# A change to a kernel

A Trainium2 kernel in raw Bass. Each change is traced through the code before it is run; then its result is given, and at the end why.

## The kernel

This version passes the check below. Parts that the changes do not touch are left out, as marked.

~~~python
from contextlib import ExitStack
import numpy as np
import concourse.bass as bass
from concourse import mybir
F32 = mybir.dt.float32
BF16 = mybir.dt.bfloat16
I32 = mybir.dt.int32
U32 = mybir.dt.uint32
ALU = mybir.AluOpType
ACT = mybir.ActivationFunctionType
AX = mybir.AxisListType
P = 128
EPS = 1e-5
MASKED = -1e30
ROUND = 1.5 * 2.0 ** 23
def decoder_layer(nc, x, ids, ctx_t, qkv_t, wo, gamma_beta, gate_t, w13_t, w2_lo_t, w2_hi_t, out):
    T, D = x.shape
    KD = D // P
    NT = T // P
    B = ids.shape[0]
    TB = NT // B
    S = T // B
    E2 = ctx_t.shape[2]
    VOCAB = 12500
    PER_EXPERT = VOCAB // E2
    E3 = gate_t.shape[2]
    TOPK = 2
    F3 = w13_t.shape[3] // 2
    F3R = F3 - P
    HALVES = 2
    BH = B // HALVES
    NT2H = T // P // HALVES + E2 - 1
    NT2 = HALVES * NT2H
    NT3 = TOPK * T // P + E3 - 1
    LOOP = 8
    FIRST = 6
    assert KD == 2 and TB == 2 and D == 256 and P < F3 <= 2 * P
    with ExitStack() as stack:
        def sb(name, shape, dt=F32):
            return stack.enter_context(nc.sbuf_tensor(name, shape, dt))
        def sem(name):
            return stack.enter_context(nc.semaphore(name))
        h2_dram = [nc.dram_tensor(f"h2_rows{h}", [T // HALVES, D], F32).ap() for h in range(HALVES)]
        y2_dram = nc.dram_tensor("y2_rows", [T + NT2 * P, D], F32).ap()
        h3_dram = nc.dram_tensor("h3_rows", [T, D], F32).ap()
        y3_dram = nc.dram_tensor("y3_rows", [TOPK * T + NT3 * P, D], F32).ap()
        bank = [stack.enter_context(nc.psum_tensor(f"bank{i}", [P, 512], F32)) for i in range(8)]
        ident = sb("ident", [P, P])
        ident_bf = sb("ident_bf", [P, P], BF16)
        causal_bf = sb("causal_bf", [P, S], BF16)
# ... lines 51 to 54 left out
        iota_part = sb("iota_part", [P, 1])
        iota_col = sb("iota_col", [P, TOPK * NT])
        pow_half = sb("pow_half", [P, TB])
        qkv_sb = sb("qkv_sb", [P, 3, KD, D])
        wo_sb = sb("wo_sb", [P, KD, D])
        gb_sb = sb("gb_sb", [P, 2, KD])
        qk_sb = sb("qk_sb", [P, KD, D])
        vo_sb = sb("vo_sb", [P, KD, D])
        ctx_sb = sb("ctx_sb", [P, KD, E2, D])
        gate_sb = sb("gate_sb", [P, KD, E3])
        w13_sb = sb("w13_sb", [P, KD, E3, 2 * F3])
        w2a_sb = sb("w2a_sb", [P, E3, D])
        w2b_sb = sb("w2b_sb", [F3R, E3, D])
        x_sb = sb("x_sb", [P, NT, D])
        h1_sb = sb("h1_sb", [P, NT, D])
        xn_sb = sb("xn_sb", [P, NT, D])
        xh_sb = sb("xh_sb", [P, NT, D])
        x1_sb = sb("x1_sb", [P, NT, D])
        h2_sb = xn_sb
        x2_sb = x_sb
        h3_sb = h1_sb
        y2_sb = xh_sb
        y3_sb = sb("y3_sb", [P, TOPK, NT, D])
        out_sb = x1_sb
        NORMS = 4
        stats = sb("stats", [P, NORMS, NT, 6])
        meanvar = sb("meanvar", [P, NORMS, NT, 2])
        vareps = sb("vareps", [P, NORMS, NT])
        rstd = sb("rstd", [P, NORMS, NT])
        shift = sb("shift", [P, B])
        xnT_sb = sb("xnT_sb", [P, 2, KD, S])
        pT_sb = sb("pT_sb", [P, 2, KD, S])
        vv_sb = sb("vv_sb", [P, 2, TB, D])
        prob_sb = sb("prob_sb", [P, 2, TB, S])
        probT_sb = sb("probT_sb", [P, 2, 3, P])
        negmax = sb("negmax", [P, NT])
        rowsum = sb("rowsum", [P, NT])
        rowinv = sb("rowinv", [P, NT])
        class Routing:
            def __init__(self, tag, E, C, tiles):
# ... lines 95 to 115 left out
                self.dest = sb(f"{tag}_dest", [P, tiles], I32)
                self.src = sb(f"{tag}_src", [P, tiles], I32)
                self.past = sb(f"{tag}_past", [P, tiles, E])
                self.tile_f = sb(f"{tag}_tile_f", [P, tiles])
# ... lines 120 to 132 left out
        ntile_offset = sb("ntile_offset", [P, HALVES * E2])
        R3 = Routing("r3", E3, TOPK * NT, NT3)
        R2.psum, R2.psum_table = bank[7], bank[7][:, 64:64 + 3 * NT2]
        R2.rows, R3.rows = T // HALVES, T
        R3.psum, R3.psum_table = bank[4], bank[5][:, 0:3 * NT3]
        ids_sb = sb("ids_sb", [NT, P], I32)
        ids_f = sb("ids_f", [NT, P])
        top_val = sb("top_val", [P, NT, 8])
        top_idx = sb("top_idx", [P, NT, 8], U32)
        gap = sb("gap", [P, NT])
        top_w = sb("top_w", [P, TOPK, NT])
        h3T_sb = sb("h3T_sb", [P, 2, KD, P])
        rows_in = sb("rows_in", [P, 4, D])
        rowsT = sb("rowsT", [P, 2, KD, P])
        silu_sb = sb("silu_sb", [P, 2, D])
        prod_sb = sb("prod_sb", [P, 2, D])
        prodT = sb("prodT", [P, 2, 2, P])
        rows_out = sb("rows_out", [P, 4, D])
        s_ids = sem("s_ids")
        s_x = [sem(f"s_x_in{b}") for b in range(B)]
        s_wattn = sem("s_wattn")
        s_wv = sem("s_wv")
        s_wo = sem("s_wo")
        s_gb = sem("s_gb")
        s_ctx = sem("s_ctx")
        s_gate = sem("s_gate")
        s_w13 = sem("s_w13")
        s_w2a = sem("s_w2a")
        s_w2b = sem("s_w2b")
        s_fill = sem("s_fill")
        s_ident = sem("s_ident")
        s_const = sem("s_const")
        s_qk = sem("s_qk")
        s_vo = sem("s_vo")
        s_qk_sb = sem("s_qk_sb")
        s_vo_sb = sem("s_vo_sb")
        s_stat = [sem(f"s_stat{n}") for n in range(NORMS)]
        s_mv = [sem(f"s_mv{n}") for n in range(NORMS)]
        s_var = [sem(f"s_var{n}") for n in range(NORMS)]
        s_rstd = [sem(f"s_rstd{n}") for n in range(NORMS)]
        s_norm = [sem(f"s_norm{n}") for n in range(NORMS)]
        s_xh = sem("s_xh")
# ... lines 175 to 206 left out
        s_out = sem("s_out")
        class ExpertBlock:
            def __init__(self, tag, routing, first_w, first_n, width, second_w, src, dst):
                self.routing, self.tiles = routing, routing.tiles
                self.first_w, self.first_n, self.width = first_w, first_n, width
                self.second_w, self.src, self.dst = second_w, src, dst
                self.s_in = [sem(f"{tag}_in{m}") for m in range(4)]
                self.s_rowsT = sem(f"{tag}_rowsT")
                self.s_rowsT_sb = sem(f"{tag}_rowsT_sb")
                self.s_first = sem(f"{tag}_first")
                self.s_silu = sem(f"{tag}_silu")
                self.s_prod = sem(f"{tag}_prod")
                self.s_prodT = sem(f"{tag}_prodT")
                self.s_prodT_sb = sem(f"{tag}_prodT_sb")
                self.s_rest_sb = sem(f"{tag}_rest_sb")
                self.s_second = sem(f"{tag}_second")
                self.s_y = sem(f"{tag}_y")
                self.s_done = [sem(f"{tag}_done{m}") for m in range(4)]
            def scattered(self, eng, tiles):
                for m in range(4):
                    eng.wait_ge(self.s_done[m], 16 * len(range(m, tiles, 4)))
        X2 = ExpertBlock("x2", R2, ctx_sb, D, D, [ctx_sb[:, k] for k in range(KD)], h2_dram, y2_dram)
        X3 = ExpertBlock("x3", R3, w13_sb, 2 * F3, F3, [w2a_sb, w2b_sb], [h3_dram], y3_dram)
        def pipeline(eng, tiles, step, turn=lambda: None):
            def at(i):
                step(i, i % 4, i // 4, i)
            turns = (tiles - 1 - FIRST) // LOOP
            if turns < 2:
                turns = 0
            for i in range(FIRST):
                at(i)
            if turns:
                with nc.Fori(0, turns, engines=(eng.engine,), hint_back_edge=True) as n:
                    turn()
                    for u in range(FIRST, FIRST + LOOP):
                        step(n * LOOP + u, u % 4, n * (LOOP // 4) + u // 4, None)
            turn()
            for i in range(FIRST + LOOP * turns, tiles + 2):
                at(i)
        block = stack.enter_context(nc.Block())
        @block.sync
        def _(sp):
            rows = x.rearrange("(c p) d -> p c d", p=P)
            for b in range(B):
                sp.dma_start(x_sb[:, b * TB:(b + 1) * TB, :], rows[:, b * TB:(b + 1) * TB, :]).then_inc(s_x[b], 16)
            sp.dma_start(ctx_sb[:, :, :, :], ctx_t).then_inc(s_ctx, 16)
            sp.dma_start(gate_sb[:, :, :], gate_t).then_inc(s_gate, 16)
            sp.dma_start(w13_sb[:, :, :, :], w13_t).then_inc(s_w13, 16)
            sp.dma_start(w2a_sb[:, :, :], w2_lo_t).then_inc(s_w2a, 16)
            sp.dma_start(w2b_sb[:, :, :], w2_hi_t).then_inc(s_w2b, 16)
            h3_rows = h3_dram.rearrange("(c p) d -> p c d", p=P)
            for b in range(B):
                sp.wait_ge(s_norm[2], TB * (b + 1))
                h2_rows = h2_dram[b // BH].rearrange("(c p) d -> p c d", p=P)
                sp.dma_start(h2_rows[:, b % BH * TB:(b % BH + 1) * TB, :], h2_sb[:, b * TB:(b + 1) * TB, :]).then_inc(s_h2_out[b], 16)
            y2_rows = y2_dram[0:T, :].rearrange("(c p) d -> p c d", p=P)
            for b in range(B):
                if b % BH == 0:
                    X2.scattered(sp, NT2H * (b // BH + 1))
                sp.dma_start(y2_sb[:, b * TB:(b + 1) * TB, :], y2_rows[:, b * TB:(b + 1) * TB, :]).then_inc(s_y2_in[b], 16)
            for b in range(B):
                sp.wait_ge(s_norm[3], b + 1)
                sp.wait_ge(s_norm3_act, b + 1)
                sp.dma_start(h3_rows[:, b * TB:(b + 1) * TB, :], h3_sb[:, b * TB:(b + 1) * TB, :]).then_inc(s_h3_out, 16)
            X3.scattered(sp, NT3)
            y3_rows = y3_dram[0:TOPK * T, :].rearrange("(k c p) d -> p k c d", k=TOPK, p=P)
            for b in range(B):
                for k in range(TOPK):
                    sp.dma_start(y3_sb[:, k, b * TB:(b + 1) * TB, :], y3_rows[:, k, b * TB:(b + 1) * TB, :]).then_inc(s_y3_in[b], 16)
            out_rows = out.rearrange("(c p) d -> p c d", p=P)
            for b in range(B):
                sp.wait_ge(s_sum, TB * (b + 1))
                sp.dma_start(out_rows[:, b * TB:(b + 1) * TB, :], out_sb[:, b * TB:(b + 1) * TB, :]).then_inc(s_out, 16)
            sp.wait_ge(s_out, 16 * B)
        @block.gpsimd
        def _(pool):
            pool.memset(ident[:, :], 0.0).then_inc(s_fill, 1)
            pool.memset(pow_half[:, :], -0.5).then_inc(s_fill, 1)
            pool.wait_ge(s_fill, 1)
            pool.affine_select(out=ident[:, :], in_=ident[:, :], compare_op=ALU.not_equal, fill=1.0, base=0,
                               pattern=[[-1, P]], channel_multiplier=1).then_inc(s_ident, 1)
            pool.memset(causal_bf[:, :], 0.0).then_inc(s_fill, 1)
            pool.memset(before_bf[:, :], 1.0).then_inc(s_fill, 1)
            pool.memset(ones_bf[:, :], 1.0).then_inc(s_fill, 1)
            pool.wait_ge(s_ident, 1)
            pool.tensor_copy(ident_bf[:, :], ident[:, :]).then_inc(s_const, 1)
            pool.wait_ge(s_fill, 5)
            pool.affine_select(out=causal_bf[:, :], in_=causal_bf[:, :], compare_op=ALU.is_ge, fill=MASKED, base=S - P,
                               pattern=[[-1, S]], channel_multiplier=1).then_inc(s_const, 1)
            pool.affine_select(out=before_bf[:, :], in_=before_bf[:, :], compare_op=ALU.is_gt, fill=0.0, base=0,
                               pattern=[[1, P]], channel_multiplier=-1).then_inc(s_const, 1)
            pool.iota(iota_slot[:, :], pattern=[[1, P]], base=0, channel_multiplier=0,
                      allow_small_or_imprecise_dtypes=True).then_inc(s_const, 1)
            pool.iota(iota_part[:, :], pattern=[[0, 1]], base=0, channel_multiplier=1,
                      allow_small_or_imprecise_dtypes=True).then_inc(s_const, 1)
            pool.iota(iota_col[:, :], pattern=[[1, TOPK * NT]], base=0, channel_multiplier=0,
                      allow_small_or_imprecise_dtypes=True).then_inc(s_const, 1)
            pool.iota(iota_bf[:, :], pattern=[[1, P]], base=0, channel_multiplier=0,
                      allow_small_or_imprecise_dtypes=True).then_inc(s_const, 1)
            for R in (R2, R3):
                pool.iota(R.spare[:, :], pattern=[[P, R.tiles]], base=R.C * P, channel_multiplier=1,
                          allow_small_or_imprecise_dtypes=True).then_inc(s_const, 1)
            def inverse_root(n, b):
                pool.wait_ge(s_var[n], b + 1)
                pool.tensor_tensor(rstd[:, n, b * TB:(b + 1) * TB], vareps[:, n, b * TB:(b + 1) * TB], pow_half[:, :],
                                   ALU.pow).then_inc(s_rstd[n], 1)
            def residual(b):
                pool.wait_ge(s_norm[0], TB * (b + 1))
                pool.tensor_tensor(xh_sb[:, b * TB:(b + 1) * TB, :], x_sb[:, b * TB:(b + 1) * TB, :],
                                   h1_sb[:, b * TB:(b + 1) * TB, :], ALU.add).then_inc(s_xh, 1)
            def half_ready(j):
                if j % NT2H == 0:
                    for b in range(BH):
                        pool.wait_ge(s_h2_out[j // NT2H * BH + b], 16)
            def route_by_slot(blk, start, ready=None, between=lambda j: None):
                def gather(j):
                    if ready is not None:
                        ready(j)
                    if j >= 4:
                        pool.wait_ge(blk.s_rowsT, j - 3)
                    pool.indirect_dma_start(
                        out=rows_in[:, j % 4, :], out_offset=None, in_=blk.src[j * len(blk.src) // blk.tiles],
                        in_offset=bass.IndirectOffsetOnAxis(ap=blk.routing.src[:, j:j + 1].bitcast(U32), axis=0),
                    ).then_inc(blk.s_in[j % 4], 16)
                def scatter(j):
                    pool.wait_ge(blk.s_y, j + 1)
                    pool.indirect_dma_start(
                        out=blk.dst, in_=rows_out[:, j % 4, :], in_offset=None,
                        out_offset=bass.IndirectOffsetOnAxis(ap=blk.routing.dest[:, j:j + 1].bitcast(U32), axis=0),
                    ).then_inc(blk.s_done[j % 4], 16)
                if start:
                    for j in range(4):
                        gather(j)
                    return
                LAG = 3
                for j in range(blk.tiles + LAG):
                    if j + 4 < blk.tiles:
                        gather(j + 4)
                    if j >= LAG:
                        scatter(j - LAG)
                    between(j - LAG)
# ... lines 348 to 356 left out
            for b in range(B):
                if b >= 1:
                    inverse_root(2, b - 1)
                if b + 3 < B:
                    inverse_root(0, b + 3)
                    inverse_root(1, b + 3)
                    residual(b + 3)
            pool.wait_ge(R2.s_ready, 1)
            route_by_slot(X2, True, half_ready)
            inverse_root(2, B - 1)
            def first_half_roots(j):
                if NT2 - 3 <= j < NT2 - 3 + BH:
                    inverse_root(3, j - (NT2 - 3))
            route_by_slot(X2, False, half_ready, first_half_roots)
            for b in range(BH, B):
                inverse_root(3, b)
            pool.wait_ge(s_h3_out, 16 * B)
            pool.wait_ge(R3.s_ready, 1)
            route_by_slot(X3, True)
            route_by_slot(X3, False)
        @block.vector
        def _(dve):
            for R in (R2, R3):
                dve.memset(R.carry[:, :], 1.0).then_inc(R.s_init, 1)
                dve.memset(R.goes_on[:, :, :], 1.0).then_inc(R.s_init, 1)
            dve.memset(half_first[:, :], 0.0).then_inc(R2.s_init, 1)
            dve.memset(half_offset[:, :], 0.0).then_inc(R2.s_init, 1)
            dve.memset(half_counted[:, :], 0.0).then_inc(R2.s_init, 1)
            dve.memset(half_last[:, :], float(E2 - 1)).then_inc(R2.s_init, 1)
            for R in (R2, R3):
                dve.wait_ge(R.s_init, 2)
                dve.memset(R.goes_on[:, :, 0:1], 0.0).then_inc(R.s_init, 1)
# ... lines 389 to 393 left out
            dve.memset(half_last[:, NT2H:NT2], float(2 * E2 - 1)).then_inc(R2.s_init, 1)
            def moments(n, src, b):
                ts = range(b * TB, (b + 1) * TB)
                for t in ts:
                    dve.bn_stats(stats[:, n, t, :], src[:, t, :]).then_inc(s_stat[n], 1)
                for t in ts:
                    dve.wait_ge(s_stat[n], t + 1)
                    dve.bn_aggr(meanvar[:, n, t, :], stats[:, n, t, :]).then_inc(s_mv[n], 1)
                dve.wait_ge(s_mv[n], TB * (b + 1))
                dve.tensor_scalar(vareps[:, n, b * TB:(b + 1) * TB], meanvar[:, n, b * TB:(b + 1) * TB, 1], EPS, None,
                                  ALU.add).then_inc(s_var[n], 1)
            def normalise(n, dst, src, b):
                dve.wait_ge(s_rstd[n], b + 1)
                for t in range(b * TB, (b + 1) * TB):
                    dve.tensor_scalar(dst[:, t, :], src[:, t, :], meanvar[:, n, t, 0:1], rstd[:, n, t:t + 1],
                                      ALU.subtract, ALU.mult).then_inc(s_norm[n], 1)
            def norm_a(b):
                dve.wait_ge(s_x[b], 16)
                moments(0, x_sb, b)
            def norm_b(b):
                normalise(0, h1_sb, x_sb, b)
                dve.wait_ge(s_norm[0], TB * (b + 1))
                moments(1, h1_sb, b)
            def norm_c(b):
                normalise(1, xn_sb, h1_sb, b)
            def row_max(b):
                for i in range(TB):
                    t = b * TB + i
                    dve.wait_ge(s_score, t + 1)
                    dve.tensor_reduce(negmax[:, t:t + 1], bank[3 + i][:, 0:(i + 1) * P], AX.X, ALU.max,
                                      negate=True).then_inc(s_max, 1)
            def prob_transposed(b):
                dve.wait_ge(s_probT, b + 1)
                if b >= 2:
                    dve.wait_ge(s_attn, b - 1)
                dve.tensor_copy(probT_sb[:, b % 2, :, :], bank[5][:, 0:3 * P]).then_inc(s_probT_sb, 1)
                dve.wait_ge(s_exp, TB * (b + 1))
                dve.reciprocal(rowinv[:, b * TB:(b + 1) * TB], rowsum[:, b * TB:(b + 1) * TB]).then_inc(s_inv, 1)
            def attention_out(b):
                dve.wait_ge(s_attn, b + 1)
                dve.wait_ge(s_inv, b + 1)
                dve.wait_ge(s_xh, b + 1)
                for i in range(TB):
                    t = b * TB + i
                    dve.scalar_tensor_tensor(out=x1_sb[:, t, :], in0=bank[6][:, i * D:(i + 1) * D],
                                             scalar=rowinv[:, t:t + 1], in1=xh_sb[:, t, :], op0=ALU.mult,
                                             op1=ALU.add).then_inc(s_x1, 1)
                dve.wait_ge(s_x1, TB * (b + 1))
                moments(2, x1_sb, b)
            def token_experts():
                dve.wait_ge(s_idsT, 1)
                dve.wait_ge(R2.s_init, 12)
                for e in range(1, E2):
                    if e > 1:
                        dve.wait_ge(R2.s_step, e - 1)
                    dve.scalar_tensor_tensor(out=R2.expert[:, :], in0=bank[7][:, 0:NT], scalar=float(e * PER_EXPERT),
                                             in1=half_first[:, :] if e == 1 else R2.expert[:, :],
                                             op0=ALU.is_ge, op1=ALU.add).then_inc(R2.s_step, 1)
                dve.wait_ge(R2.s_step, E2 - 1)
            class Steps:
                def __init__(self, R, done):
                    self.R, self.n = R, done
                def step(self, ins):
                    self.n += 1
                    ins.then_inc(self.R.s_step, 1)
                def join(self):
                    dve.wait_ge(self.R.s_step, self.n)
            def slot_onehot(R):
                E, C = R.E, R.C
                dve.tensor_tensor(R.onehot[:, :, :], iota_slot[:, 0:E].rearrange("p (e o) -> p e o", o=1).to_broadcast([P, E, C]),
                                  R.expert[:, :].rearrange("p (o c) -> p o c", o=1).to_broadcast([P, E, C]),
                                  ALU.is_equal).then_inc(R.s_onehot, 1)
            def slot_ranks(R, done):
                own = Steps(R, done)
                step, join = own.step, own.join
                E, C, NTL = R.E, R.C, R.tiles
# ... lines 470 to 510 left out
            def slot_rows(R, done):
                own = Steps(R, done)
                step, join = own.step, own.join
                C, NTL = R.C, R.tiles
# ... lines 515 to 517 left out
                step(dve.tensor_tensor(R.at_tile[:, :, 2, :],
                                       iota_slot[:, 0:NTL].rearrange("p (o j) -> p o j", o=1).to_broadcast([P, C, NTL]),
                                       R.tile_of[:, :].rearrange("p (c o) -> p c o", o=1).to_broadcast([P, C, NTL]),
                                       ALU.is_equal))
                step(dve.scalar_tensor_tensor(out=R.row_of[:, :], in0=R.tile_of[:, :], scalar=float(-P), in1=R.slot[:, :],
# ... lines 523 to 525 left out
                step(dve.tensor_tensor(R.at_tile[:, :, 1, :], R.at_tile[:, :, 2, :],
                                       iota_col[:, 0:C].rearrange("p (c o) -> p c o", o=1).to_broadcast([P, C, NTL]),
                                       ALU.mult))
                for c in range(C):
# ... lines 530 to 532 left out
            def slot_tables(R, done):
# ... lines 534 to 544 left out
                join()
                dve.tensor_scalar(R.src[:, :], R.dest[:, :], R.rows - 1, None, ALU.bitwise_and).then_inc(R.s_ready, 1)
            def expert_vector(blk, after=lambda i: None):
                factor0 = blk.first_n - blk.width
                def step(i, m, q, known):
                    def rows_transposed(j, mj):
                        dve.wait_ge(blk.s_rowsT, j + 1)
                        if known is None or known >= 1:
                            dve.wait_ge(blk.s_first, j - 1)
                        dve.tensor_copy(rowsT[:, mj % 2, :, :], bank[mj % 2][:, 0:D]).then_inc(blk.s_rowsT_sb, 1)
                    if known == 0:
                        dve.wait_ge(blk.s_rowsT, 1)
                        dve.tensor_copy(rowsT[:, 0, :, :], bank[0][:, 0:D]).then_inc(blk.s_rowsT_sb, 1)
                    if known is None or known + 1 < blk.tiles:
                        rows_transposed(i + 1, m + 1)
                    if blk is X3 and (known is None or 2 <= known):
                        dve.wait_ge(blk.s_prodT, i - 1)
                        if known is None or known >= 4:
                            dve.wait_ge(blk.s_second, i - 3)
                        dve.tensor_copy(prodT[0:F3R, m % 2, 1, :], bank[m % 2][0:F3R, D:D + P]).then_inc(blk.s_rest_sb, 1)
                    if known is None or known < blk.tiles:
                        dve.wait_ge(blk.s_silu, i + 1)
                        if known is None or known >= 2:
                            dve.wait_ge(blk.s_prodT, i - 1)
                        dve.tensor_tensor(prod_sb[:, m % 2, 0:blk.width], silu_sb[:, m % 2, 0:blk.width],
                                          bank[2 + m % 2][:, factor0:factor0 + blk.width], ALU.mult).then_inc(blk.s_prod, 1)
                    after(known)
                pipeline(dve, blk.tiles, step)
            norm_a(0)
            norm_a(1)
            norm_b(0)
            dve.wait_ge(s_ids, 16)
            dve.tensor_copy(ids_f[:, :], ids_sb[:, :]).then_inc(s_idsf, 1)
            norm_a(2)
            norm_b(1)
            norm_c(0)
            token_experts()
            dve.wait_ge(s_const, 9)
            slot_onehot(R2)
# ... lines 584 to 604 left out
            def second_residual(b):
                dve.wait_ge(s_y2_in[b], 16)
                dve.tensor_tensor(x2_sb[:, b * TB:(b + 1) * TB, :], x1_sb[:, b * TB:(b + 1) * TB, :],
                                  y2_sb[:, b * TB:(b + 1) * TB, :], ALU.add).then_inc(s_x2, 1)
                dve.wait_ge(s_x2, b + 1)
                moments(3, x2_sb, b)
            def second_norm(b):
                t = b * TB
                dve.wait_ge(s_rstd[3], b + 1)
                dve.scalar_tensor_tensor(out=shift[:, b:b + 1], in0=meanvar[:, 3, t + 1, 0:1], scalar=-1.0,
                                         in1=rstd[:, 3, t + 1:t + 2], op0=ALU.mult, op1=ALU.mult).then_inc(s_shift, 1)
                dve.tensor_scalar(h3_sb[:, t, :], x2_sb[:, t, :], meanvar[:, 3, t, 0:1], rstd[:, 3, t:t + 1],
                                  ALU.subtract, ALU.mult).then_inc(s_norm[3], 1)
            def best_two(t):
                dve.wait_ge(s_logit, t + 1)
                lg = bank[2 + t % 2][:, 0:E3]
                dve.max(top_val[:, t, :], lg).then_inc(s_max8, 1)
                dve.wait_ge(s_max8, t + 1)
                dve.max_index(top_idx[:, t, :], top_val[:, t, :], lg).then_inc(s_idx8, 1)
            def first_half(i):
                n = i - (NT2 - 2)
                if 0 <= n < BH:
                    second_residual(n)
                if BH <= n < 2 * BH:
                    second_norm(n - BH)
# ... lines 630 to 638 left out
            dve.wait_ge(s_idx8, NT)
            dve.tensor_copy(R3.expert[:, :].rearrange("p (k t) -> p t k", k=TOPK), top_idx[:, :, 0:TOPK]).then_inc(R3.s_step, 1)
            dve.tensor_tensor(gap[:, :], top_val[:, :, 0], top_val[:, :, 1], ALU.subtract).then_inc(s_gap, 1)
            dve.wait_ge(R3.s_init, 3)
            dve.wait_ge(R3.s_step, 1)
            slot_onehot(R3)
            slot_tables(R3, slot_rows(R3, slot_ranks(R3, 1)))
# ... lines 646 to 659 left out
        def _(act):
# ... lines 661 to 665 left out
            act.wait_ge(s_qk, 1)
            act.activation(qk_sb[:, :, :], bank[3][:, :], ACT.Copy).then_inc(s_qk_sb, 1)
            def xn_transposed(b):
                act.wait_ge(s_xnT, b + 1)
                if b == 0:
                    act.wait_ge(s_gb, 16)
                if b >= 2:
                    act.wait_ge(s_score, TB * (b - 1))
                for k in range(KD):
                    act.activation(xnT_sb[:, b % 2, k, :], bank[0][:, k * S:(k + 1) * S], ACT.Identity,
                                   bias=gb_sb[:, 1, k:k + 1], scale=gb_sb[:, 0, k:k + 1]).then_inc(s_xnT_sb, 1)
            def projected_keys(b):
                act.wait_ge(s_pT, b + 1)
                if b >= 2:
                    act.wait_ge(s_score, TB * (b - 1))
                act.activation(pT_sb[:, b % 2, :, :], bank[1][:, :], ACT.Copy, scale=float(D) ** -0.5).then_inc(s_pT_sb, 1)
            def projected_values(b):
                act.wait_ge(s_vv, b + 1)
                if b >= 2:
                    act.wait_ge(s_attn, b - 1)
                act.activation(vv_sb[:, b % 2, :, :], bank[2][:, :], ACT.Copy).then_inc(s_vv_sb, 1)
            def exponentials(b):
                for i in range(TB):
                    t = b * TB + i
                    act.wait_ge(s_max, t + 1)
                    if b >= 2 and i == 0:
                        act.wait_ge(s_probT, b - 1)
                    act.activation(prob_sb[:, b % 2, i, 0:(i + 1) * P], bank[3 + i][:, 0:(i + 1) * P],
                                   ACT.Exp, bias=negmax[:, t:t + 1], accum_out=rowsum[:, t:t + 1]).then_inc(s_exp, 1)
            xn_transposed(0)
            act.wait_ge(s_vo, 1)
            act.activation(vo_sb[:, :, :], bank[4][:, :], ACT.Copy).then_inc(s_vo_sb, 1)
            projected_keys(0)
            xn_transposed(1)
# ... lines 700 to 707 left out
            def expert_scalar(blk):
                def step(i, m, q, known):
                    if known is None or known >= 2:
                        act.wait_ge(blk.s_prodT, i - 1)
                        if known is None or known >= 4:
                            act.wait_ge(blk.s_second, i - 3)
                        n = D if blk is X2 else P
                        act.activation(prodT[:, m % 2, 0:n // P, :], bank[4 + m % 2][:, 0:n], ACT.Copy).then_inc(blk.s_prodT_sb, 1)
                    if known is None or known < blk.tiles:
                        act.wait_ge(blk.s_first, i + 1)
                        if known is None or known >= 2:
                            act.wait_ge(blk.s_prod, i - 1)
                        act.activation(silu_sb[:, m % 2, 0:blk.width], bank[2 + m % 2][:, 0:blk.width], ACT.Silu).then_inc(blk.s_silu, 1)
                    if known is None or known >= 2:
                        act.wait_ge(blk.s_second, i - 1)
                        if known is None or known >= 6:
                            act.wait_ge(blk.s_done[(m + 2) % 4], (q - (1 if m < 2 else 0)) * 16)
                        act.activation(rows_out[:, (m + 2) % 4, :], bank[6 + m % 2][:, 0:D], ACT.Copy).then_inc(blk.s_y, 1)
                pipeline(act, blk.tiles, step)
            expert_scalar(X2)
            for t in range(NT):
                if t % TB == 0:
                    b = t // TB
                    act.wait_ge(s_shift, b + 1)
                    act.activation(h3_sb[:, t + 1, :], x2_sb[:, t + 1, :], ACT.Identity, bias=shift[:, b:b + 1],
                                   scale=rstd[:, 3, t + 1:t + 2]).then_inc(s_norm3_act, 1)
                act.wait_ge(s_h3T, t + 1)
                if t >= 2:
                    act.wait_ge(s_logit, t - 1)
                act.activation(h3T_sb[:, t % 2, :, :], bank[t % 2][:, 0:D], ACT.Copy).then_inc(s_h3T_sb, 1)
            act.wait_ge(s_gap, 1)
            for k in range(TOPK):
                act.activation(top_w[:, k, :], gap[:, :], ACT.Sigmoid, scale=1.0 - 2.0 * k).then_inc(s_topw, 1)
            expert_scalar(X3)
        @block.tensor
        def _(pe):
            def product(dst, lhs, rhs, signal=None):
                for k, (a, c) in enumerate(zip(lhs, rhs)):
                    ins = pe.matmul(dst, a, c, start=(k == 0), stop=(k == len(lhs) - 1))
                if signal is not None:
                    ins.then_inc(signal, 1)
            def cols(a, k):
                return a[:, k * P:(k + 1) * P]
            pe.wait_ge(s_wattn, 16)
            for i in range(KD):
                product(bank[3][:, i * D:(i + 1) * D], [cols(qkv_sb[:, 0, k, :], i) for k in range(KD)],
                        [qkv_sb[:, 1, k, :] for k in range(KD)], s_qk if i == KD - 1 else None)
            def value_output_weights():
                pe.wait_ge(s_wv, 16)
                pe.wait_ge(s_wo, 16)
                for i in range(KD):
                    product(bank[4][:, i * D:(i + 1) * D], [cols(qkv_sb[:, 2, k, :], i) for k in range(KD)],
                            [wo_sb[:, k, :] for k in range(KD)], s_vo if i == KD - 1 else None)
            def transpose_xn(b):
                pe.wait_ge(s_norm[1], TB * (b + 1))
                if b == 0:
                    pe.wait_ge(s_ident, 1)
                else:
                    pe.wait_ge(s_xnT_sb, KD * b)
                for k in range(KD):
                    for i in range(TB):
                        ins = pe.transpose(bank[0][:, k * S + i * P:k * S + (i + 1) * P], cols(xn_sb[:, b * TB + i, :], k), ident[:, :])
                ins.then_inc(s_xnT, 1)
            def project_keys(b):
                xT = xnT_sb[:, b % 2]
                pe.wait_ge(s_xnT_sb, KD * (b + 1))
                if b == 0:
                    pe.wait_ge(s_qk_sb, 1)
                else:
                    pe.wait_ge(s_pT_sb, b)
                for j in range(KD):
                    product(bank[1][:, j * S:(j + 1) * S], [cols(qk_sb[:, k, :], j) for k in range(KD)],
                            [xT[:, k, :] for k in range(KD)], s_pT if j == KD - 1 else None)
            def project_values(b):
                xT = xnT_sb[:, b % 2]
                if b == 0:
                    pe.wait_ge(s_vo_sb, 1)
                else:
                    pe.wait_ge(s_vv_sb, b)
                for i in range(TB):
                    product(bank[2][:, i * D:(i + 1) * D], [cols(xT[:, k, :], i) for k in range(KD)],
                            [vo_sb[:, k, :] for k in range(KD)], s_vv if i == TB - 1 else None)
# ... lines 790 to 804 left out
            def transpose_probs(b):
                pe.wait_ge(s_exp, TB * (b + 1))
                if b >= 1:
                    pe.wait_ge(s_probT_sb, b)
                for n, (i, j) in enumerate(((0, 0), (1, 0), (1, 1))):
                    ins = pe.transpose(bank[5][:, n * P:(n + 1) * P], cols(prob_sb[:, b % 2, i, :], j), ident[:, :])
                ins.then_inc(s_probT, 1)
            def attend(b):
                pe.wait_ge(s_probT_sb, b + 1)
                pe.wait_ge(s_vv_sb, b + 1)
                if b >= 1:
                    pe.wait_ge(s_x1, TB * b)
                vv, pT = vv_sb[:, b % 2], probT_sb[:, b % 2]
                product(bank[6][:, 0:D], [pT[:, 0, :]], [vv[:, 0, :]])
                product(bank[6][:, D:2 * D], [pT[:, 1, :], pT[:, 2, :]], [vv[:, 0, :], vv[:, 1, :]], s_attn)
            def slot_counts(R):
                pe.wait_ge(R.s_onehot, 1)
                flat = R.onehot[:, :, :].rearrange("p e c -> p (e c)")
                pe.matmul(R.psum[:, 0:R.E * R.C], before_bf[:, :], flat, start=True, stop=True)
                pe.matmul(R.psum[:, 256:256 + R.E * R.C], ones_bf[:, :], flat, start=True, stop=True).then_inc(R.s_counts, 1)
            def slot_table(R):
                for c in range(R.C):
                    pe.wait_ge(R.s_rows, c + 1)
                    ins = pe.matmul(R.psum_table, R.at_row[:, c, :], R.at_tile[:, c, :, :].rearrange("p a j -> p (a j)"),
                                    start=(c == 0), stop=(c == R.C - 1))
                ins.then_inc(R.s_table, 1)
            def expert_tensor(blk):
                experts = blk.routing.tile_expert
                loaded = {}
                def load_expert(j):
                    return pe.value_load(experts[0:1, bass.ds(j, 1)], min_val=0, max_val=blk.first_w.shape[2] - 1)
                def rows_transpose(j, m, q, known):
                    pe.wait_ge(blk.s_in[m % 4], q * 16)
                    if known is None or known >= 2:
                        pe.wait_ge(blk.s_rowsT_sb, j - 1)
                    if blk is X3 and (known is None or known >= 4):
                        pe.wait_ge(blk.s_rest_sb, j - 3)
                    for k in range(KD):
                        ins = pe.transpose(bank[m % 2][:, k * P:(k + 1) * P], cols(rows_in[:, m % 4, :], k), ident[:, :])
                    ins.then_inc(blk.s_rowsT, 1)
                def step(i, m, q, known):
                    if known is None or known < blk.tiles:
                        loaded[2] = load_expert(i)
                    if 0 not in loaded and (known is None or known >= 2):
                        loaded[0] = load_expert(i - 2)
                    if known == 0:
                        rows_transpose(0, 0, 1, 0)
                    if known is None or known >= 2:
                        pe.wait_ge(blk.s_prod, i - 1)
                        if known is None or known >= 4:
                            pe.wait_ge(blk.s_prodT_sb, i - 3)
                            if blk is X3:
                                pe.wait_ge(blk.s_rest_sb, i - 3)
                        src, dst = prod_sb[:, m % 2], bank[4 + m % 2]
                        pe.transpose(dst[:, 0:P], src[:, 0:P], ident[:, :])
                        if blk is X2:
                            rest = dst[:, P:2 * P]
                        else:
                            rest = bank[m % 2][0:blk.width - P, D:D + P]
                            if known is None or known < blk.tiles:
                                pe.wait_ge(blk.s_rowsT_sb, i + 1)
                        pe.transpose(rest, src[:, P:blk.width], ident[:, :]).then_inc(blk.s_prodT, 1)
                    if known is None or known + 1 < blk.tiles:
                        rows_transpose(i + 1, (m + 1) % 4, q + (2 if m == 3 else 1), None if known is None else known + 1)
                    if known is None or known < blk.tiles:
                        e = loaded[2]
                        pe.wait_ge(blk.s_rowsT_sb, i + 1)
                        if known is None or known >= 2:
                            pe.wait_ge(blk.s_prod, i - 1)
                        product(bank[2 + m % 2][:, 0:blk.first_n], [rowsT[:, m % 2, k, :] for k in range(KD)],
                                [blk.first_w[:, k, bass.ds(e, 1), :] for k in range(KD)], blk.s_first)
                    if known is None or known >= 2:
                        e = loaded[0]
                        pe.wait_ge(blk.s_prodT_sb, i - 1)
                        if blk is X3:
                            pe.wait_ge(blk.s_rest_sb, i - 1)
                        if known is None or known >= 4:
                            pe.wait_ge(blk.s_y, i - 3)
                        rest = blk.width - P
                        product(bank[6 + m % 2][:, 0:D], [prodT[:, m % 2, 0, :], prodT[0:rest, m % 2, 1, :]],
                                [blk.second_w[0][:, bass.ds(e, 1), :], blk.second_w[1][:, bass.ds(e, 1), :]], blk.s_second)
                    fresh = {k - 1: v for k, v in loaded.items() if k > 0}
                    loaded.clear()
                    loaded.update(fresh)
                def turn():
                    loaded.clear()
                pipeline(pe, blk.tiles, step, turn)
            transpose_xn(0)
            pe.wait_ge(s_idsf, 1)
            pe.transpose(bank[7][:, 0:NT], ids_f[:, :], ident[0:NT, 0:NT]).then_inc(s_idsT, 1)
            value_output_weights()
            project_keys(0)
            transpose_xn(1)
# ... lines 898 to 916 left out
            def gate(t):
                if t == 0:
                    pe.wait_ge(s_gate, 16)
                pe.wait_ge(s_h3T_sb, t + 1)
                if t >= 2:
                    pe.wait_ge(s_idx8, t - 1)
                product(bank[2 + t % 2][:, 0:E3], [h3T_sb[:, t % 2, k, :] for k in range(KD)],
                        [gate_sb[:, k, :] for k in range(KD)], s_logit)
            for t in range(NT):
                pe.wait_ge(s_norm[3] if t % TB == 0 else s_norm3_act, t // TB + 1)
                if t >= 2:
                    pe.wait_ge(s_h3T_sb, t - 1)
                for k in range(KD):
                    ins = pe.transpose(bank[t % 2][:, k * P:(k + 1) * P], cols(h3_sb[:, t, :], k), ident[:, :])
                ins.then_inc(s_h3T, 1)
                if t % (NT // 2) > 0:
                    gate(t - 1)
                if (t + 1) % (NT // 2) == 0:
                    gate(t)
            slot_counts(R3)
            slot_table(R3)
            for s in (s_w13, s_w2a, s_w2b):
                pe.wait_ge(s, 16)
            pe.wait_ge(R3.s_ready, 1)
            expert_tensor(X3)
def build(nc, args):
    decoder_layer(nc, *args)
def kernel(**inputs):
    import concourse.bacc as _bacc
    from concourse import mybir as _mybir
    from concourse.bass_utils import run_bass_kernel_spmd as _run
    a = {k: np.asarray(v) for k, v in inputs.items()}
    x = a["x"]
    T, D = x.shape[0] * x.shape[1], x.shape[2]
    KD = D // P
    ctx, qkv, wo = a["ctx_2048"], a["L0_attn_qkv"], a["L0_attn_o_proj"]
    w1, w2, w3, gate = a["L0_ffn_w1"], a["L0_ffn_w2"], a["L0_ffn_w3"], a["L0_ffn_gate_w"]
    E2, E3 = ctx.shape[0], gate.shape[0]
    laid = {
        "x": x.reshape(T, D),
# ... lines 957 to 960 left out
        "gamma_beta": np.stack([a["L0_attn_gamma"], a["L0_attn_beta"]]).reshape(2, KD, P).transpose(2, 0, 1),
        "gate_t": gate.reshape(E3, KD, P).transpose(2, 1, 0),
        "w13_t": np.concatenate([w1, w3], axis=1).reshape(E3, -1, KD, P).transpose(3, 2, 0, 1),
        "w2_lo_t": w2[:, :, 0:P].transpose(2, 0, 1),
        "w2_hi_t": w2[:, :, P:].transpose(2, 0, 1),
    }
    nc = _bacc.Bacc("TRN2", target_bir_lowering=False, num_devices=1)
    arrays, args = {}, []
    for name, v in laid.items():
        v = np.ascontiguousarray(v)
        arrays[f"in_{name}"] = v
        args.append(nc.dram_tensor(f"in_{name}", v.shape, _mybir.dt.from_np(v.dtype), kind="ExternalInput").ap())
    args.append(nc.dram_tensor("out_rows", [T, D], _mybir.dt.float32, kind="ExternalOutput").ap())
# ... lines 974 to 977 left out
~~~

## The check

Each version is built for the chip and then run in the instruction-level simulator with its race detector on. The run must end, and the outputs must be finite and agree with the reference within bounds. A version can fail by a data race, a semaphore race, a deadlock, NaN or inf, wrong values, a read of memory that it has not written, or a refusal by the build. The simulator fills memory that was never written with NaN and refuses most reads of bytes that still belong to an earlier tile.

## Change 1, to the kernel above

~~~diff
--- before.py
+++ after.py
@@ -3,6 +3,7 @@
 import concourse.bass as bass
 from concourse import mybir
 F32 = mybir.dt.float32
+F32R = mybir.dt.float32r
 BF16 = mybir.dt.bfloat16
 I32 = mybir.dt.int32
 U32 = mybir.dt.uint32
@@ -64,7 +65,7 @@
         gate_sb = sb("gate_sb", [P, KD, E3])
         w13_sb = sb("w13_sb", [P, KD, E3, 2 * F3])
         w2a_sb = sb("w2a_sb", [P, E3, D])
-        w2b_sb = sb("w2b_sb", [F3R, E3, D])
+        w2r_sb = sb("w2r_sb", [P, E3, D], F32R)
         x_sb = sb("x_sb", [P, NT, D])
         h1_sb = sb("h1_sb", [P, NT, D])
         xn_sb = sb("xn_sb", [P, NT, D])
@@ -75,6 +76,7 @@
         h3_sb = h1_sb
         y2_sb = xh_sb
         y3_sb = sb("y3_sb", [P, TOPK, NT, D])
+        w2_rest = y3_sb[:, :, :, :].rearrange("p k t d -> p (k t) d")[:, 0:E3, :]
         out_sb = x1_sb
         NORMS = 4
         stats = sb("stats", [P, NORMS, NT, 6])
@@ -147,6 +149,8 @@
         silu_sb = sb("silu_sb", [P, 2, D])
         prod_sb = sb("prod_sb", [P, 2, D])
         prodT = sb("prodT", [P, 2, 2, P])
+        rest_sb = sb("rest_sb", [P, 2, 4, F3R], F32R)
+        restT = sb("restT", [P, 2, P], F32R)
         rows_out = sb("rows_out", [P, 4, D])
         s_ids = sem("s_ids")
         s_x = [sem(f"s_x_in{b}") for b in range(B)]
@@ -158,7 +162,9 @@
         s_gate = sem("s_gate")
         s_w13 = sem("s_w13")
         s_w2a = sem("s_w2a")
-        s_w2b = sem("s_w2b")
+        s_w2_rest = sem("s_w2_rest")
+        s_w2_high = sem("s_w2_high")
+        s_w2_low = sem("s_w2_low")
         s_fill = sem("s_fill")
         s_ident = sem("s_ident")
         s_const = sem("s_const")
@@ -216,6 +222,8 @@
                 self.s_first = sem(f"{tag}_first")
                 self.s_silu = sem(f"{tag}_silu")
                 self.s_prod = sem(f"{tag}_prod")
+                self.s_high = sem(f"{tag}_high")
+                self.s_low = sem(f"{tag}_low")
                 self.s_prodT = sem(f"{tag}_prodT")
                 self.s_prodT_sb = sem(f"{tag}_prodT_sb")
                 self.s_rest_sb = sem(f"{tag}_rest_sb")
@@ -226,7 +234,7 @@
                 for m in range(4):
                     eng.wait_ge(self.s_done[m], 16 * len(range(m, tiles, 4)))
         X2 = ExpertBlock("x2", R2, ctx_sb, D, D, [ctx_sb[:, k] for k in range(KD)], h2_dram, y2_dram)
-        X3 = ExpertBlock("x3", R3, w13_sb, 2 * F3, F3, [w2a_sb, w2b_sb], [h3_dram], y3_dram)
+        X3 = ExpertBlock("x3", R3, w13_sb, 2 * F3, F3, [w2a_sb], [h3_dram], y3_dram)
         def pipeline(eng, tiles, step, turn=lambda: None):
             def at(i):
                 step(i, i % 4, i // 4, i)
@@ -253,7 +261,8 @@
             sp.dma_start(gate_sb[:, :, :], gate_t).then_inc(s_gate, 16)
             sp.dma_start(w13_sb[:, :, :, :], w13_t).then_inc(s_w13, 16)
             sp.dma_start(w2a_sb[:, :, :], w2_lo_t).then_inc(s_w2a, 16)
-            sp.dma_start(w2b_sb[:, :, :], w2_hi_t).then_inc(s_w2b, 16)
+            for g in range(4):
+                sp.dma_start(w2_rest[g * F3R:(g + 1) * F3R, :, :], w2_hi_t).then_inc(s_w2_rest, 16)
             h3_rows = h3_dram.rearrange("(c p) d -> p c d", p=P)
             for b in range(B):
                 sp.wait_ge(s_norm[2], TB * (b + 1))
@@ -370,7 +379,13 @@
             route_by_slot(X2, False, half_ready, first_half_roots)
             for b in range(BH, B):
                 inverse_root(3, b)
+            pool.wait_ge(s_w2_high, 1)
+            pool.wait_ge(s_rstd[3], B)
+            low = slice(2 * F3R, P)
+            pool.tensor_tensor(w2r_sb[low, :, :], w2_rest[low, :, :], w2r_sb[low, :, :].bitcast(F32),
+                               ALU.subtract).then_inc(s_w2_low, 1)
             pool.wait_ge(s_h3_out, 16 * B)
+            pool.wait_ge(s_w2_low, 1)
             pool.wait_ge(R3.s_ready, 1)
             route_by_slot(X3, True)
             route_by_slot(X3, False)
@@ -561,13 +576,22 @@
                         dve.wait_ge(blk.s_prodT, i - 1)
                         if known is None or known >= 4:
                             dve.wait_ge(blk.s_second, i - 3)
-                        dve.tensor_copy(prodT[0:F3R, m % 2, 1, :], bank[m % 2][0:F3R, D:D + P]).then_inc(blk.s_rest_sb, 1)
+                        dve.tensor_copy(restT[:, m % 2, :], bank[m % 2][:, D:D + P]).then_inc(blk.s_rest_sb, 1)
                     if known is None or known < blk.tiles:
                         dve.wait_ge(blk.s_silu, i + 1)
                         if known is None or known >= 2:
                             dve.wait_ge(blk.s_prodT, i - 1)
                         dve.tensor_tensor(prod_sb[:, m % 2, 0:blk.width], silu_sb[:, m % 2, 0:blk.width],
                                           bank[2 + m % 2][:, factor0:factor0 + blk.width], ALU.mult).then_inc(blk.s_prod, 1)
+                        if blk is X3:
+                            last = prod_sb[:, m % 2, P:F3].rearrange("p (o f) -> p o f", o=1).to_broadcast([P, 2, F3R])
+                            halves = rest_sb[:, m % 2, :, :].rearrange("p (r h) f -> p r h f", h=2)
+                            high, low = halves[:, :, 0, :], halves[:, :, 1, :]
+                            dve.wait_ge(blk.s_prod, i + 1)
+                            dve.tensor_copy(high, last).then_inc(blk.s_high, 1)
+                            dve.wait_ge(blk.s_high, i + 1)
+                            dve.tensor_tensor(low, last, high.bitcast(F32),
+                                              ALU.subtract).then_inc(blk.s_low, 1)
                     after(known)
                 pipeline(dve, blk.tiles, step)
             norm_a(0)
@@ -725,6 +749,8 @@
                         act.activation(rows_out[:, (m + 2) % 4, :], bank[6 + m % 2][:, 0:D], ACT.Copy).then_inc(blk.s_y, 1)
                 pipeline(act, blk.tiles, step)
             expert_scalar(X2)
+            act.wait_ge(s_w2_rest, 16 * 4)
+            act.activation(w2r_sb[:, :, :], w2_rest, ACT.Copy).then_inc(s_w2_high, 1)
             for t in range(NT):
                 if t % TB == 0:
                     b = t // TB
@@ -850,7 +876,7 @@
                     if known == 0:
                         rows_transpose(0, 0, 1, 0)
                     if known is None or known >= 2:
-                        pe.wait_ge(blk.s_prod, i - 1)
+                        pe.wait_ge(blk.s_low if blk is X3 else blk.s_prod, i - 1)
                         if known is None or known >= 4:
                             pe.wait_ge(blk.s_prodT_sb, i - 3)
                             if blk is X3:
@@ -858,12 +884,13 @@
                         src, dst = prod_sb[:, m % 2], bank[4 + m % 2]
                         pe.transpose(dst[:, 0:P], src[:, 0:P], ident[:, :])
                         if blk is X2:
-                            rest = dst[:, P:2 * P]
+                            rest, last = dst[:, P:2 * P], src[:, P:D]
                         else:
-                            rest = bank[m % 2][0:blk.width - P, D:D + P]
+                            rest = bank[m % 2][:, D:D + P]
+                            last = rest_sb[:, m % 2, :, :].rearrange("p g f -> p (g f)").bitcast(F32)
                             if known is None or known < blk.tiles:
                                 pe.wait_ge(blk.s_rowsT_sb, i + 1)
-                        pe.transpose(rest, src[:, P:blk.width], ident[:, :]).then_inc(blk.s_prodT, 1)
+                        pe.transpose(rest, last, ident[:, :]).then_inc(blk.s_prodT, 1)
                     if known is None or known + 1 < blk.tiles:
                         rows_transpose(i + 1, (m + 1) % 4, q + (2 if m == 3 else 1), None if known is None else known + 1)
                     if known is None or known < blk.tiles:
@@ -880,9 +907,12 @@
                             pe.wait_ge(blk.s_rest_sb, i - 1)
                         if known is None or known >= 4:
                             pe.wait_ge(blk.s_y, i - 3)
-                        rest = blk.width - P
-                        product(bank[6 + m % 2][:, 0:D], [prodT[:, m % 2, 0, :], prodT[0:rest, m % 2, 1, :]],
-                                [blk.second_w[0][:, bass.ds(e, 1), :], blk.second_w[1][:, bass.ds(e, 1), :]], blk.s_second)
+                        lhs = [prodT[:, m % 2, k, :] for k in range(len(blk.second_w))]
+                        rhs = [w[:, bass.ds(e, 1), :] for w in blk.second_w]
+                        if blk is X3:
+                            lhs.append(restT[:, m % 2, :])
+                            rhs.append(w2r_sb[:, bass.ds(e, 1), :])
+                        product(bank[6 + m % 2][:, 0:D], lhs, rhs, blk.s_second)
                     fresh = {k - 1: v for k, v in loaded.items() if k > 0}
                     loaded.clear()
                     loaded.update(fresh)
@@ -935,8 +965,9 @@
                     gate(t)
             slot_counts(R3)
             slot_table(R3)
-            for s in (s_w13, s_w2a, s_w2b):
+            for s in (s_w13, s_w2a):
                 pe.wait_ge(s, 16)
+            pe.wait_ge(s_w2_low, 1)
             pe.wait_ge(R3.s_ready, 1)
             expert_tensor(X3)
 def build(nc, args):
~~~

### Trace

1. The diff, hunk by hunk.
- `F32R` is added as a dtype name.
- `w2b_sb` [F3R, E3, D] goes; `w2r_sb` [P, E3, D] in F32R comes.
- `w2_rest` is a view of `y3_sb`, its first E3 rows of the merged (k t) axis.
- `rest_sb` [P, 2, 4, F3R] and `restT` [P, 2, P] are new, both F32R.
- Semaphores: `s_w2b` is replaced by `s_w2_rest`, `s_w2_high`, `s_w2_low`; each block gains `s_high` and `s_low`.
- X3's `second_w` shrinks to `[w2a_sb]`.
- SP issues four loads of `w2_hi_t` into partition groups of `w2_rest`.
- Pool subtracts into `w2r_sb[low]` before X3 routing.
- DVE copies all of `bank[m % 2][:, D:D + P]` to `restT`, and after each X3 product writes high and low parts into `rest_sb`.
- ACT copies `w2_rest` to `w2r_sb` after X2.
- PE waits on `s_low` for X3, transposes `rest_sb`, and appends a `restT` by `w2r_sb` matmul.
- PE's final waits drop `s_w2b` and add `s_w2_low`.

2. Shapes. The four groups span 4·F3R, and `restT` holds P rows, so F3R must be 32 and F3 160. The printed assert gives only P < F3 <= 2P; the value itself comes from the input weights, not printed. Every new line (`4`, `slice(2 * F3R, P)`, the P-wide transpose) agrees on 32. With 32 the loads fill partitions 0-31, 32-63, 64-95 and 96-127, so ACT's 128-partition read finds no gap.

3. Does `w2_rest` fit in `y3_sb`? It needs E3 <= TOPK·NT. `slot_counts` puts E3·TOPK·NT columns at `R.psum[:, 256:256 + R.E * R.C]` in a 512-column bank, so E3·C <= 256. The opening calls `norm_a(2)`, so B is at least 3 and C = 4B at least 12; with T//2 used as a bit mask, T is a power of two, so B >= 4 and C >= 16. Hence E3 <= 16 <= C. The view fits.

4. Does a y3 load overwrite weights still being read? The y3 loads follow `X3.scattered(sp, NT3)`. Scatters need X3 rows, which need PE past `pe.wait_ge(s_w2_low, 1)`. Pool raises that on the subtraction itself, the last reader of `w2_rest`, and Pool had waited `s_w2_high`, raised by ACT's read. Both readers precede the overwrite by semaphores.

5. Load count. Four DMAs add 16 each; `act.wait_ge(s_w2_rest, 16 * 4)` is the total of all of them. The Trainium skill warns that partial counts on a shared DMA semaphore prove nothing; 64 is the full count, so no mixture of early completions can meet it. Pool reads the same bytes after `s_w2_high`, thus after the loads.

6. Values of `w2r_sb`. ACT writes the rounded weight in all four groups. Pool replaces partitions 64-127 by weight minus rounded weight, in place, elementwise, and the bitcast input starts at the same partition as the output. So groups 0, 1 hold H and groups 2, 3 hold L. In `rest_sb`, `(r h)` with h=2 gives groups 0, 2 = high and 1, 3 = low. The contraction is hH + lH + hL + lL = (h+l)(H+L). The pairing is complete. No operand is in PSUM for Pool.

7. Could the Pool waits stall for ever? `s_w2_high` needs ACT to end `expert_scalar(X2)`, whose last `s_done` waits are fed by scatters Pool already issued, and SP loads issued before any SP wait. `s_rstd[3]` at B counts Pool's own earlier `inverse_root(3, b)`, BH of them in `first_half_roots` and the rest just above. ACT's copy needs nothing from h3, so `s_h3_out` behind it forms no loop. No cycle appears.

8. DVE split, first trips. Step 0: product raises `s_prod` to 1; `wait_ge(blk.s_prod, 1)`; high copy raises `s_high` to 1; wait 1; subtraction raises `s_low` to 1. The Trainium skill says a same-engine read after write on VectorE needs a semaphore; both are waited. `last` is [P, 2, 32] with a zero step, `halves[:, :, 0, :]` is [P, 2, 32]: equal shapes, both SBUF inputs starting at partition 0.
Step 2 reuses slot 0: before the product DVE waits `s_prodT` at 1, meaning PE has transposed tile 0 from both `prod_sb` and `rest_sb`. A middle step i=9 waits 8, covering tile 7 in slot 1. In the last tile step, i = NT3-1, it waits NT3-2, covering tile NT3-3. The slots are free each time.

9. PE side. At step i PE transposes tile i-2 after `s_low` reaches i-1, which DVE raised in its step i-2. DVE step i then waits `s_prodT` at i-1 for the `restT` copy. PE's extra wait `s_rowsT_sb` at i+1 is fed in DVE step i-1. The added DVE instructions wait only on DVE increments, so no new circular wait arises. At i = NT3 and NT3+1, `s_low` must reach NT3-1 and NT3; NT3 tiles supply it. PE's later `s_prod` wait at i-1 still guards bank 2 or 3.

10. Does the taller transpose collide in the bank? It now covers all quadrants of `bank[m % 2]`. At step i=5 PE writes bank 1, columns 256-383, after `s_rowsT_sb` at 6: DVE has copied tile 5 out of bank 1. Earlier rest data of tile 1 is gone by `s_rest_sb` at 2. DVE copies tile 3's rest after `s_prodT` at 4. PE's next write to bank 1, `rows_transpose(7)` in step 6, waits `s_rest_sb` at 4, which is tile 3 copied. With no tile left at the end, the bank's last row copy belongs to tile i-2, already consumed by its first product. DVE and PE never share the bank at once.

11. `restT` reuse: step i writes for tile i-2 after `s_second` at i-3, the matmul of tile i-4 in the same slot. PE reads after `s_rest_sb` at i-1. The transpose writes 128 rows, all four groups, so `tensor_copy` of the full bank height meets no unwritten rows.

12. Accumulation group. For X3, lhs is `prodT` slot 0 and `restT`, rhs is `w2a_sb` [P, 1, D] and `w2r_sb` [P, 1, D]; start on the first only, stop on the second, the signal on the second. Both operands of the new matmul are F32R, each written as F32R by ACT, Pool or DVE. The transpose reads an F32 bitcast with the F32 `ident`, so no dtype mix there. Whether the builder limits F32R further, the Trainium skill does not say. For X2, `len(blk.second_w)` is 2 and the width is 256, giving the same operands as before.

13. Space. `w2r_sb` takes the per-partition bytes `w2b_sb` took; `rest_sb` adds 1 KiB and `restT` 1 KiB. Growth is small and the total cannot be formed from what is printed.

14. Weighing. No access lacks an ordering wait, and the split reproduces the full product to the F32R residuals. The riskiest new access is `w2_rest` inside `y3_sb`; `X3.scattered(sp, NT3)` closes it through `s_w2_low`. Residual doubt lies in builder rules for F32R and the space total. The forecast is a pass.

Verdict before the run: it passes the check (chance of passing: 84 in 100).

### Result

The version passed the check.

## Why change 1 passed

A near version failed with a data race:

~~~text
RaceCondition: Serialization hazard (Pool instruction with Q7 core 0 reading SBUF partitions 64-79 then Pool instruction with Q7 core 4 reading SBUF partitions 64-79): the earlier instruction is Pool instruction #69 and engine Pool is only synchronized with Pool instructions through #68 when the current instruction issues; two Q7 cores both reading, or both writing, the same 16 SBUF partitions at the same time can corrupt data and hang the Pool engine (seen on trn2 hardware). Make the Pool engine wait for the earlier instruction's completion before it issues the current one.
Earlier instruction:
[cut]
~~~

From that version to this one:

~~~diff
--- before.py
+++ after.py
@@ -386,4 +386,5 @@
                                ALU.subtract).then_inc(s_w2_low, 1)
             pool.wait_ge(s_h3_out, 16 * B)
+            pool.wait_ge(s_w2_low, 1)
             pool.wait_ge(R3.s_ready, 1)
             route_by_slot(X3, True)
~~~

Pool's new subtraction works on `low = slice(2 * F3R, P)`. With F3R at 32, the value that `for g in range(4)` and the P-row view imply, its operands start at partition 64. Q7 cores count from an operand's start, so core 0 reads partitions 64-79 there. An operand starting at 0 gives those partitions to core 4. A neighbouring Pool instruction that starts at 0 must therefore not overlap the subtraction.

Behind it, `pool.wait_ge(s_w2_low, 1)` keeps this right: Pool issues nothing further until the subtraction has completed. The other two waits there, `s_h3_out` and `R3.s_ready`, are not raised by the subtraction, and the first four gathers of `route_by_slot(X3, True)` wait on nothing of it. In front, `pool.wait_ge(s_rstd[3], B)` covers Pool's last `inverse_root`.

The near version lacks only the `s_w2_low` line. Its message names core 0, then core 4, both on 64-79, with the earlier instruction, #69, not yet synchronised. The pair is likely the subtraction and the first X3 gather, which reads its offsets in `R3.src` from partition 0. The rule about two cores on the same partitions comes from the message. The Trainium skill, on GPSIMD, says that consecutive Pool instructions are no barrier between cores.

On a chip. No chip run of this version is shown, and a pass in the simulator leaves that open.

The trace in hindsight. The outcome was forecast, but the place that could most easily have broken was not examined. Step 7 treats the Pool waits only as a possible stall, and step 4 uses `s_w2_low` only for reuse of `y3_sb`; neither asks whether the subtraction, starting at partition 64, may overlap the next Pool instruction. Step 14 ranks `w2_rest` inside `y3_sb` as the riskiest access, while the near run failed on the Pool wait.

The counts in steps 8 to 11 recount correctly. Step 2 rests on F3R being 32, inferred rather than printed. The pass settles the doubts in steps 12 and 13: the build accepted the F32R operands and the space.

To carry over. When a change adds a Pool compute instruction whose operands start at a partition other than 0, check that Pool waits for the completion of its Pool neighbours before it and of itself before the next, since different Q7 cores may then serve the same 16 partitions.
